# A change to a kernel

A Trainium2 kernel in Tile. Each change is traced through the code before it is run; then its result is given, and at the end why.

## The inputs

From the reference program:

~~~python
kernel_name = 'mk_gnn_preln_d1_gnn_r32_7f1e64'
_drawn_inputs = setup_inputs
def setup_inputs(seed: int=0):
    np.random.seed(seed)
    _w = jnp.asarray
    def _rec_inputs():
        import jax
        import jax.numpy as jnp
        _gk = jax.random.key(seed)
        x = -0.0003929 + 0.9999 * jax.random.normal(jax.random.fold_in(_gk, 1), (512, 1024), jnp.float32)
        _s = jax.random.randint(jax.random.fold_in(_gk, 2), (4096,), 0, 512, jnp.int32)
        _d = jax.random.randint(jax.random.fold_in(_gk, 3), (4096,), 0, 512, jnp.int32)
        _loop = jnp.arange(512, dtype=jnp.int32)
        src = jnp.concatenate([_s, _d, _loop])
        dst = jnp.concatenate([_d, _s, _loop])
        _o = jnp.argsort(dst, stable=True)
        src = src[_o]
        dst = dst[_o]
        return (x, src, dst)
    x, src, dst = _rec_inputs()
    def _L0_gnn_setup():
        import jax, jax.numpy as jnp
        import numpy as np
        NH, NO = (128, 384)
        N = NH + NO
        E_HH, E_OO, E_HO = (256, 1280, 512)
        E = E_HH + E_OO + E_HO
        D = 1024
        key = jax.random.key(seed)
        ks = jax.random.split(key, 12)
        w = lambda k, s: jax.random.normal(k, s, jnp.float32) * 0.02
        return {'n_f': jax.random.normal(ks[0], (N, D), jnp.float32), 'W_hh': w(ks[1], (2 * D, D)), 'b_hh': jnp.zeros((D,), jnp.float32), 'W_oo': w(ks[2], (2 * D, D)), 'b_oo': jnp.zeros((D,), jnp.float32), 'W_ho': w(ks[3], (2 * D, D)), 'b_ho': jnp.zeros((D,), jnp.float32), 'W_a': w(ks[4], (D, 1)), 'b_a': jnp.zeros((1,), jnp.float32), 'W_hn': w(ks[5], (2 * D, D)), 'b_hn': jnp.zeros((D,), jnp.float32), 'W_on': w(ks[6], (2 * D, D)), 'b_on': jnp.zeros((D,), jnp.float32), 'edge_src': jax.random.randint(ks[7], (E,), 0, N, jnp.int32), 'edge_dst': jax.random.randint(ks[8], (E,), 0, N, jnp.int32)}
    _L0_gnn_all = _L0_gnn_setup()
    _L0_gnn_in = {k: v for k, v in _L0_gnn_all.items() if k in ('W_hh', 'b_hh', 'W_oo', 'b_oo', 'W_ho', 'b_ho', 'W_a', 'b_a', 'W_hn', 'b_hn', 'W_on', 'b_on')}
    del _L0_gnn_all
    return {'x': x, 'src': src, 'dst': dst, 'L0_gnn_W_hh': _L0_gnn_in['W_hh'], 'L0_gnn_b_hh': _L0_gnn_in['b_hh'], 'L0_gnn_W_oo': _L0_gnn_in['W_oo'], 'L0_gnn_b_oo': _L0_gnn_in['b_oo'], 'L0_gnn_W_ho': _L0_gnn_in['W_ho'], 'L0_gnn_b_ho': _L0_gnn_in['b_ho'], 'L0_gnn_W_a': _L0_gnn_in['W_a'], 'L0_gnn_b_a': _L0_gnn_in['b_a'], 'L0_gnn_W_hn': _L0_gnn_in['W_hn'], 'L0_gnn_b_hn': _L0_gnn_in['b_hn'], 'L0_gnn_W_on': _L0_gnn_in['W_on'], 'L0_gnn_b_on': _L0_gnn_in['b_on']}
def setup_inputs(seed=0):
    import zlib
    import numpy as np
    out = dict(_drawn_inputs(seed))
    spreads = {'L0_gnn_b_hh': (0.0, 2.0),
     'L0_gnn_b_oo': (0.0, 2.0),
     'L0_gnn_b_ho': (0.0, 0.8),
     'L0_gnn_b_hn': (0.0, 0.1),
     'L0_gnn_b_on': (0.0, 0.1)}
    factors = {'L0_gnn_W_hh': 8.0, 'L0_gnn_W_oo': 8.0, 'L0_gnn_W_ho': 6.667, 'L0_gnn_W_a': 6.285}
    for name, (base, spread) in spreads.items():
        noise = np.random.default_rng([zlib.crc32(name.encode()), seed]).standard_normal(out[name].shape)
        drawn = base * np.exp(spread * noise) if base else spread * noise
        out[name] = jnp.asarray(drawn.astype(out[name].dtype))
    for name, factor in factors.items():
        out[name] = (out[name] * factor).astype(out[name].dtype)
    return out
~~~

## The kernel

This version passes the check below.

~~~python
from contextlib import ExitStack
import concourse.bass as bass
import concourse.tile as tile
from concourse import bass_isa, mybir
from concourse._compat import with_exitstack
from concourse.masks import make_identity
F32 = mybir.dt.float32
F32R = mybir.dt.float32r
BF16 = mybir.dt.bfloat16
F16 = mybir.dt.float16
I32 = mybir.dt.int32
AF = mybir.ActivationFunctionType
ALU = mybir.AluOpType
AX = mybir.AxisListType
PSUM = bass.MemoryType.PSUM
LOW = -1.0e38
EPS = 1e-5
def layernorm_relu(nc, pool, xt, out, tag):
    P, D = xt.shape
    st = pool.tile([P, 2, 6], F32, name=f"{tag}_st")
    for c in range(2):
        nc.vector.bn_stats(out=st[:, c], in_=xt[:, c * (D // 2):(c + 1) * (D // 2)])
    mv = pool.tile([P, 2], F32, name=f"{tag}_mv")
    nc.vector.bn_aggr(out=mv, in_=st)
    v = pool.tile([P, 4], F32, name=f"{tag}_rs")
    nc.vector.tensor_scalar(v[:, 0:1], mv[:, 1:2], EPS, None, op0=ALU.add)
    nc.scalar.activation(v[:, 3:4], v[:, 0:1], AF.Sqrt)
    nc.vector.reciprocal(v[:, 1:2], v[:, 3:4])
    nc.vector.tensor_tensor(v[:, 2:3], v[:, 1:2], v[:, 1:2], ALU.mult)
    nc.vector.tensor_scalar(v[:, 2:3], v[:, 2:3], v[:, 0:1], -0.5, op0=ALU.mult, op1=ALU.mult)
    nc.vector.tensor_scalar(v[:, 2:3], v[:, 2:3], 1.5, v[:, 1:2], op0=ALU.add, op1=ALU.mult)
    nc.vector.tensor_scalar(v[:, 3:4], mv[:, 0:1], v[:, 2:3], -1.0, op0=ALU.mult, op1=ALU.mult)
    nc.scalar.activation(out, xt, AF.Relu, bias=v[:, 3:4], scale=v[:, 2:3])
def general_path(tc, x, src, dst, W, b, w_a, b_a, out, ge):
    nc = tc.nc
    N, D = x.shape
    P = 128
    KD = D // P
    MT = N // P
    NT = src.shape[0] // P
    H = 512
    NH = D // H
    types = [("hh", 0, 2), ("oo", 2, 12), ("ho", 12, NT)]
    kinds = {}
    for t, lo, hi in types:
        for j in range(lo, hi):
            kinds[j] = t
    with ExitStack() as ctx:
        cp = ctx.enter_context(tc.tile_pool(name="ge_c", bufs=1))
        wp = ctx.enter_context(tc.tile_pool(name="ge_w", bufs=1))
        wk = ctx.enter_context(tc.tile_pool(name="ge_k", bufs=2))
        ps = ctx.enter_context(tc.tile_pool(name="ge_p", bufs=2, space=PSUM))
        pa = ctx.enter_context(tc.tile_pool(name="ge_a", bufs=1, space=PSUM))
        ident = cp.tile([P, P], F32, name="ge_ident")
        make_identity(nc, ident)
        ones = cp.tile([1, P], F32, name="ge_ones")
        nc.vector.memset(ones, 1.0)
        onec = cp.tile([P, 1], F32, name="ge_onec")
        nc.vector.memset(onec, 1.0)
        iota = cp.tile([P, N], F32, name="ge_iota")
        nc.gpsimd.iota(iota, pattern=[[1, N]], base=0, channel_multiplier=0,
                       allow_small_or_imprecise_dtypes=True)
        wab = cp.tile([P, D], F32, name="ge_wa")
        nc.sync.dma_start(out=wab, in_=w_a.rearrange("d o -> o d").to_broadcast([P, D]))
        bab = cp.tile([P, 1], F32, name="ge_ba")
        nc.sync.dma_start(out=bab, in_=b_a[None, :].to_broadcast([P, 1]))
        idx = {}
        for name, ap in (("s", src), ("d", dst)):
            row_i = wk.tile([NT, P], I32, name=f"ge_{name}ri")
            nc.sync.dma_start(out=row_i, in_=ap.rearrange("(j p) -> j p", p=P))
            row = wk.tile([NT, P], F32, name=f"ge_{name}r")
            nc.vector.tensor_copy(row, row_i)
            pt = ps.tile([P, H], F32, name="ge_mm")
            nc.tensor.transpose(pt[:, :NT], row, ident[:NT, :NT])
            f = cp.tile([P, NT], F32, name=f"ge_{name}f")
            nc.vector.tensor_copy(f, pt[:, :NT])
            i = cp.tile([P, NT], I32, name=f"ge_{name}i")
            nc.vector.tensor_copy(i, f)
            idx[name] = (f, i)
        src_f, src_i = idx["s"]
        dst_f, dst_i = idx["d"]
        h = cp.tile([P, MT, D], F32, name="ge_h")
        hT = cp.tile([P, KD, N], F32, name="ge_hT")
        for m in range(MT):
            xt = wk.tile([P, D], F32, name="ge_x")
            nc.sync.dma_start(out=xt, in_=x[m * P:(m + 1) * P])
            layernorm_relu(nc, wk, xt, h[:, m], "ge")
            for k in range(KD):
                pt = ps.tile([P, H], F32, name="ge_mm")
                nc.tensor.transpose(pt[:, :P], h[:, m, k * P:(k + 1) * P], ident)
                nc.scalar.copy(hT[:, k, m * P:(m + 1) * P], pt[:, :P])
        def half_product(lhsT, w_top, bias, put, ms):
            for n in range(NH):
                wt = wp.tile([P, KD, H], F32, name="ge_wt")
                nc.sync.dma_start(
                    out=wt, in_=w_top[:, n * H:(n + 1) * H].rearrange("(k p) n -> p k n", p=P))
                if bias is not None:
                    bt = wk.tile([1, H], F32, name="ge_bt")
                    nc.sync.dma_start(out=bt, in_=bias[None, n * H:(n + 1) * H])
                for m in ms:
                    pt = ps.tile([P, H], F32, name="ge_mm")
                    for k in range(KD):
                        nc.tensor.matmul(pt, lhsT[:, k, m * P:(m + 1) * P], wt[:, k], start=(k == 0),
                                         stop=(k == KD - 1 and bias is None))
                    if bias is not None:
                        nc.tensor.matmul(pt, ones, bt, start=False, stop=True)
                    put(m, n, pt)
        tabs = {}
        for t, _, _ in types:
            for part in range(2):
                tab = tc.dram_tile([N, D], F32, name=f"ge_t_{t}{part}")
                tabs[t, part] = tab
                def put(m, n, pt, tab=tab):
                    o = wk.tile([P, H], F32, name="ge_o")
                    nc.scalar.copy(o, pt)
                    nc.scalar.dma_start(out=tab[m * P:(m + 1) * P, n * H:(n + 1) * H], in_=o)
                half_product(hT, W[t][part * D:(part + 1) * D], b[t] if part else None, put, range(MT))
        L = cp.tile([P, NT], F32, name="ge_L")
        R = cp.tile([P, N], F32, name="ge_R")
        nc.vector.memset(R, LOW)
        for j in range(NT):
            a = wk.tile([P, D], F32, name="ge_ga")
            nc.gpsimd.indirect_dma_start(out=a, out_offset=None, in_=tabs[kinds[j], 0],
                                         in_offset=bass.IndirectOffsetOnAxis(ap=src_i[:, j:j + 1], axis=0))
            c = wk.tile([P, D], F32, name="ge_gb")
            nc.gpsimd.indirect_dma_start(out=c, out_offset=None, in_=tabs[kinds[j], 1],
                                         in_offset=bass.IndirectOffsetOnAxis(ap=dst_i[:, j:j + 1], axis=0))
            nc.vector.tensor_tensor(a, a, c, ALU.add)
            nc.vector.scalar_tensor_tensor(c, a, 0.0, wab, op0=ALU.max, op1=ALU.mult,
                                           accum_out=L[:, j:j + 1])
            nc.vector.tensor_tensor(L[:, j:j + 1], L[:, j:j + 1], bab, ALU.add)
            pen = wk.tile([P, N], F32, name="ge_pen")
            nc.vector.tensor_scalar(pen, iota, dst_f[:, j:j + 1], LOW, op0=ALU.not_equal, op1=ALU.mult)
            nc.vector.scalar_tensor_tensor(R, pen, L[:, j:j + 1], R, op0=ALU.add, op1=ALU.max)
        M = cp.tile([P, N], F32, name="ge_M")
        nc.gpsimd.partition_all_reduce(M, R, P, bass_isa.ReduceOp.max)
        nc.vector.tensor_scalar(M, M, LOW / 2, None, op0=ALU.max)
        mat_ps = pa.tile([P, MT, N], F32, name="ge_mat")
        for j in range(NT):
            pen = wk.tile([P, N], F32, name="ge_pen")
            nc.vector.tensor_scalar(pen, iota, dst_f[:, j:j + 1], LOW, op0=ALU.not_equal, op1=ALU.mult)
            nc.vector.scalar_tensor_tensor(pen, pen, L[:, j:j + 1], M, op0=ALU.add, op1=ALU.subtract)
            ex = wk.tile([P, N], F32, name="ge_ex")
            nc.scalar.activation(ex, pen, AF.Exp)
            oh = wk.tile([P, N], F32, name="ge_oh")
            nc.vector.tensor_scalar(oh, iota, src_f[:, j:j + 1], None, op0=ALU.is_equal)
            for s in range(MT):
                nc.tensor.matmul(mat_ps[:, s], oh[:, s * P:(s + 1) * P], ex, start=(j == 0), stop=(j == NT - 1))
        mat = cp.tile([P, MT, N], F32, name="ge_mats")
        for s in range(MT):
            nc.vector.tensor_copy(mat[:, s], mat_ps[:, s])
        rden = cp.tile([P, MT], F32, name="ge_rden")
        for m in range(MT):
            pt = ps.tile([P, H], F32, name="ge_mm")
            for s in range(MT):
                nc.tensor.matmul(pt[:, :1], mat[:, s, m * P:(m + 1) * P], onec, start=(s == 0), stop=(s == MT - 1))
            nc.vector.tensor_scalar(rden[:, m:m + 1], pt[:, :1], 0.5, None, op0=ALU.max)
        nc.vector.reciprocal(rden, rden)
        zT = cp.tile([P, KD, N], F32, name="ge_zT")
        for k in range(KD):
            pt = ps.tile([P, H], F32, name="ge_mm")
            for s in range(MT):
                nc.tensor.matmul(pt, h[:, s, k * P:(k + 1) * P], mat[:, s], start=(s == 0), stop=(s == MT - 1))
            nc.vector.tensor_copy(zT[:, k], pt)
        top = cp.tile([P, MT, D], F32, name="ge_top")
        for t, ms in (("hn", range(0, 1)), ("on", range(1, MT))):
            def put_top(m, n, pt):
                nc.scalar.copy(top[:, m, n * H:(n + 1) * H], pt)
            half_product(hT, W[t][:D], b[t], put_top, ms)
            def put_out(m, n, pt):
                cols = slice(n * H, (n + 1) * H)
                o = wk.tile([P, H], F32, name="ge_o")
                nc.vector.scalar_tensor_tensor(o, pt, rden[:, m:m + 1], top[:, m, cols],
                                               op0=ALU.mult, op1=ALU.add)
                xt = wk.tile([P, H], F32, name="ge_xo")
                nc.sync.dma_start(out=xt, in_=x[m * P:(m + 1) * P, cols])
                nc.vector.scalar_tensor_tensor(o, o, 0.0, xt, op0=ALU.max, op1=ALU.add)
                nc.scalar.dma_start(out=out[m * P:(m + 1) * P, cols], in_=o)
            half_product(zT, W[t][D:], None, put_out, ms)
@with_exitstack
def gnn_kernel(ctx, tc, x, src, dst, W_hh, b_hh, W_oo, b_oo, W_ho, b_ho, W_a, b_a, W_hn, b_hn, W_on, b_on, out):
    W = {"hh": W_hh, "oo": W_oo, "ho": W_ho, "hn": W_hn, "on": W_on}
    b = {"hh": b_hh, "oo": b_oo, "ho": b_ho, "hn": b_hn, "on": b_on}
    general_path(tc, x, src, dst, W, b, W_a, b_a, out, None)
_INS = ["x", "src", "dst", "L0_gnn_W_hh", "L0_gnn_b_hh", "L0_gnn_W_oo", "L0_gnn_b_oo", "L0_gnn_W_ho", "L0_gnn_b_ho",
        "L0_gnn_W_a", "L0_gnn_b_a", "L0_gnn_W_hn", "L0_gnn_b_hn", "L0_gnn_W_on", "L0_gnn_b_on"]
_OUTS = [((512, 1024), "float32")]
def kernel(**inputs):
    import numpy as _np
    import concourse.bacc as _bacc
    from concourse.bass_utils import run_bass_kernel_spmd as _run
    nc = _bacc.Bacc("TRN2", target_bir_lowering=False, num_devices=1)
    arrays, args = {}, []
    for name in _INS:
        a = _np.ascontiguousarray(inputs[name])
        n = f"in_{name}_dram"
        args.append(nc.dram_tensor(n, a.shape, mybir.dt.from_np(a.dtype), kind="ExternalInput").ap())
        arrays[n] = a
    for i, (shape, dt) in enumerate(_OUTS):
        args.append(nc.dram_tensor(f"out_{i}_dram", shape, mybir.dt.from_np(_np.dtype(dt)),
                                   kind="ExternalOutput").ap())
    with tile.TileContext(nc) as tc:
        gnn_kernel(tc, *args)
    if not nc.is_finalized():
        nc.finalize()
    r = _run(nc, [arrays], core_ids=[0])
    return r.results[0]["out_0_dram"]
~~~

## The check

Each version is built for the chip and then run in the instruction-level simulator with its race detector on. The run must end, and the outputs must be finite and agree with the reference within bounds. A version can fail by a data race, a semaphore race, a deadlock, NaN or inf, wrong values, a read of memory that it has not written, or a refusal by the build. The simulator fills memory that was never written with NaN and refuses most reads of bytes that still belong to an earlier tile. Tile gives a tile its slot at its first write; tiles of one tag take their slots in the order in which the code first writes them, while other ready work may be reordered; a deadlock over slots is found when the kernel is built.

## Change 1, to the kernel above

~~~diff
--- before.py
+++ after.py
@@ -1,3 +1,4 @@
+from collections import deque
 from contextlib import ExitStack
 import concourse.bass as bass
 import concourse.tile as tile
@@ -15,6 +16,9 @@
 PSUM = bass.MemoryType.PSUM
 LOW = -1.0e38
 EPS = 1e-5
+NPIECE = 18
+RATE = 3
+POOL_MOD, POOL_SET = 2, (1,)
 def layernorm_relu(nc, pool, xt, out, tag):
     P, D = xt.shape
     st = pool.tile([P, 2, 6], F32, name=f"{tag}_st")
@@ -31,7 +35,7 @@
     nc.vector.tensor_scalar(v[:, 2:3], v[:, 2:3], 1.5, v[:, 1:2], op0=ALU.add, op1=ALU.mult)
     nc.vector.tensor_scalar(v[:, 3:4], mv[:, 0:1], v[:, 2:3], -1.0, op0=ALU.mult, op1=ALU.mult)
     nc.scalar.activation(out, xt, AF.Relu, bias=v[:, 3:4], scale=v[:, 2:3])
-def general_path(tc, x, src, dst, W, b, w_a, b_a, out, ge):
+def general_path(tc, x, src, dst, W, b, w_a, b_a, out):
     nc = tc.nc
     N, D = x.shape
     P = 128
@@ -177,11 +181,419 @@
                 nc.vector.scalar_tensor_tensor(o, o, 0.0, xt, op0=ALU.max, op1=ALU.add)
                 nc.scalar.dma_start(out=out[m * P:(m + 1) * P, cols], in_=o)
             half_product(zT, W[t][D:], None, put_out, ms)
+def fast_path(tc, x, src, dst, W, b, w_a, b_a, out):
+    nc = tc.nc
+    N, D = x.shape
+    P = 128
+    KD = D // P
+    MT = N // P
+    NT = src.shape[0] // P
+    H = 512
+    NH = D // H
+    WD = 64
+    groups = [("hh", 0, 2)] + [("oo", 2 + 5 * i, 7 + 5 * i) for i in range(2)] + \
+             [("ho", 12 + 7 * i, 19 + 7 * i) for i in range(8)]
+    NG = len(groups)
+    GM = 7
+    first = {"hh": 0, "oo": 1, "ho": 3}
+    BI = {t: i for i, t in enumerate(b)}
+    ctx = ExitStack()
+    with ctx:
+        pool = lambda name, bufs, **k: ctx.enter_context(tc.tile_pool(name=name, bufs=bufs, **k))
+        cp = pool("c", 1)
+        wp = pool("w", NPIECE)
+        rp = pool("raw", 3)
+        big = pool("big", 1)
+        pd = pool("pd", 2, space=PSUM)
+        pe = pool("pe", 4, space=PSUM)
+        pm = pool("pm", 1, space=PSUM)
+        h_tab = tc.dram_tile([N, D], F32, name="h_tab")
+        top_tab = tc.dram_tile([N, D], F32, name="top_tab")
+        dst_row = tc.dram_tile([NT, P], F16, name="dst_row")
+        a_tab = {(t, n): tc.dram_tile([N, H], F32, name=f"a_{t}{n}") for t in ("ho", "oo") for n in range(NH)}
+        lo_count = [0]
+        def split(raw, hi, lo):
+            nc.scalar.copy(hi, raw)
+            lo_count[0] += 1
+            eng = nc.gpsimd if lo_count[0] % POOL_MOD in POOL_SET else nc.vector
+            eng.tensor_tensor(lo, raw, hi.bitcast(F32), ALU.subtract)
+        def load_unit(name, rows):
+            his, los = [], []
+            for i in range(KD // 2):
+                raw = rp.tile([P, 2, H], F32, name="raw")
+                nc.sync.dma_start(out=raw, in_=rows(i))
+                hi = wp.tile([P, 2, H], F32R, name="piece")
+                lo = wp.tile([P, 2, H], F32R, name="piece")
+                split(raw, hi, lo)
+                his.append(hi)
+                los.append(lo)
+            return his, los
+        def load_w(t, part, n):
+            w = W[t][part * D:(part + 1) * D, n * H:(n + 1) * H].rearrange("(i k p) n -> i p k n", k=2, p=P)
+            return load_unit(f"{t}{part}{n}", lambda i: w[i])
+        def product(pt, lh, ll, unit, start=True, stop=True):
+            his, los = unit
+            for k in range(KD):
+                s = start and k == 0
+                nc.tensor.matmul(pt, lh(k), his[k // 2][:, k % 2], start=s, stop=False)
+                nc.tensor.matmul(pt, lh(k), los[k // 2][:, k % 2], start=False, stop=False)
+                nc.tensor.matmul(pt, ll(k), his[k // 2][:, k % 2], start=False, stop=(stop and k == KD - 1))
+        xt0 = rp.tile([P, D], F32, name="raw")
+        nc.sync.dma_start(out=xt0, in_=x[0:P])
+        rows = {}
+        for name, ap in (("d", dst), ("s", src)):
+            r = cp.tile([NT, P], I32, name=f"{name}_ri")
+            nc.scalar.dma_start(out=r, in_=ap.rearrange("(j p) -> j p", p=P))
+            rows[name] = r
+        ident = cp.tile([P, P], F32, name="ident")
+        make_identity(nc, ident)
+        unit = {}
+        unit["ho", 0, 0] = load_w("ho", 0, 0)
+        hTh = big.tile([P, KD, N], F32R, name="hTh")
+        hTl = big.tile([P, KD, N], F32R, name="hTl")
+        def ln_tile(m, xt):
+            h = rp.tile([P, D], F32, name="raw")
+            layernorm_relu(nc, cp, xt, h, f"ln{m}")
+            nc.scalar.dma_start(out=h_tab[m * P:(m + 1) * P], in_=h)
+            for c in range(2):
+                pt = pe.tile([P, 4, P], F32, name="pe")
+                for i in range(4):
+                    nc.tensor.transpose(pt[:, i], h[:, (4 * c + i) * P:(4 * c + i + 1) * P], ident)
+                hi = hTh[:, 4 * c:4 * c + 4, m * P:(m + 1) * P]
+                nc.scalar.copy(hi, pt)
+                nc.vector.tensor_tensor(hTl[:, 4 * c:4 * c + 4, m * P:(m + 1) * P], pt, hi.bitcast(F32), ALU.subtract)
+        ln_tile(0, xt0)
+        for m in range(1, MT):
+            xt = rp.tile([P, D], F32, name="raw")
+            nc.sync.dma_start(out=xt, in_=x[m * P:(m + 1) * P])
+            ln_tile(m, xt)
+        rf = {}
+        for name in ("d", "s"):
+            f = cp.tile([NT, P], F32, name=f"{name}_rf")
+            nc.vector.tensor_copy(f, rows[name])
+            rf[name] = f
+        d16 = cp.tile([NT, P], F16, name="d16")
+        nc.vector.tensor_copy(d16, rows["d"])
+        nc.scalar.dma_start(out=dst_row, in_=d16)
+        mnx = cp.tile([NT, 2], F32, name="mnx")
+        nc.vector.tensor_reduce(mnx[:, 0:1], rf["d"], axis=AX.X, op=ALU.min)
+        nc.vector.tensor_reduce(mnx[:, 1:2], rf["d"], axis=AX.X, op=ALU.max)
+        pt = pd.tile([P, 4, P], F32, name="pd")
+        nc.tensor.transpose(pt[:, 0, :NT], rf["d"], ident[:NT, :NT])
+        nc.tensor.transpose(pt[:, 1, :NT], rf["s"], ident[:NT, :NT])
+        for i in range(2):
+            nc.tensor.matmul(pt[:, 2 + i, :NT], mnx[:, i:i + 1].to_broadcast([NT, P]), ident[:NT, :NT],
+                             start=True, stop=True)
+        dst_f = cp.tile([P, NT], F32, name="dst_f")
+        nc.vector.tensor_copy(dst_f, pt[:, 0, :NT])
+        src_f = cp.tile([P, NT], F32, name="src_f")
+        nc.vector.tensor_copy(src_f, pt[:, 1, :NT])
+        src_i = cp.tile([P, NT], I32, name="src_i")
+        nc.vector.tensor_copy(src_i, src_f)
+        mm = cp.tile([P, 2, NT], F32, name="mm")
+        nc.vector.tensor_copy(mm, pt[:, 2:4, :NT])
+        base = cp.tile([P, NG], F32, name="base")
+        last = cp.tile([P, NG], F32, name="last")
+        for t, g0, ng, j0, nt in (("hh", 0, 1, 0, 2), ("oo", 1, 2, 2, 5), ("ho", 3, 8, 12, 7)):
+            v = mm[:, :, j0:j0 + ng * nt].rearrange("p a (g t) -> p a g t", t=nt)
+            nc.vector.tensor_reduce(base[:, g0:g0 + ng], v[:, 0], axis=AX.X, op=ALU.min)
+            nc.vector.tensor_reduce(last[:, g0:g0 + ng], v[:, 1], axis=AX.X, op=ALU.max)
+        nc.vector.tensor_scalar(base, base, float(N - WD), None, op0=ALU.min)
+        nc.vector.tensor_tensor(last, last, base, ALU.subtract)
+        flag = cp.tile([P, 1], F32, name="flag")
+        nc.vector.tensor_reduce(flag, last, axis=AX.X, op=ALU.max)
+        nc.vector.tensor_scalar(flag, flag, float(WD), None, op0=ALU.is_ge)
+        ints = cp.tile([1, NG + 1], I32, name="ints")
+        nc.vector.tensor_copy(ints[:, :NG], base[0:1])
+        nc.vector.tensor_copy(ints[:, NG:NG + 1], flag[0:1])
+        flag_d = tc.dram_tile([1, 1], I32, name="flag_d")
+        nc.scalar.dma_start(out=flag_d, in_=ints[:, NG:NG + 1])
+        regs = [nc.values_load(ints[0:1, g:g + 1], engines=[mybir.EngineType.DVE, mybir.EngineType.Activation],
+                               min_val=0, max_val=N - WD,
+                               skip_runtime_bounds_check_because="the value is clamped to its range on chip")
+                for g in range(NG)]
+        rel = cp.tile([P, NT], F32, name="rel")
+        for g, (t, j0, j1) in enumerate(groups):
+            nc.vector.tensor_scalar(rel[:, j0:j1], dst_f[:, j0:j1], base[:, g:g + 1], None, op0=ALU.subtract)
+        iota = cp.tile([P, WD], F32, name="iota")
+        nc.gpsimd.iota(iota, pattern=[[1, WD]], base=0, channel_multiplier=0, allow_small_or_imprecise_dtypes=True)
+        iota_n = cp.tile([P, N], F16, name="iota_n")
+        nc.gpsimd.iota(iota_n, pattern=[[1, N]], base=0, channel_multiplier=0, allow_small_or_imprecise_dtypes=True)
+        pmod = cp.tile([P, 1], F32, name="pmod")
+        nc.gpsimd.iota(pmod, pattern=[[0, 1]], base=0, channel_multiplier=1, allow_small_or_imprecise_dtypes=True)
+        over = cp.tile([P, 1], F32, name="over")
+        nc.vector.tensor_scalar(over, pmod, float(WD), -float(WD), op0=ALU.is_ge, op1=ALU.mult)
+        nc.vector.tensor_tensor(pmod, pmod, over, ALU.add)
+        pwin = cp.tile([P, NG], F32, name="pwin")
+        nc.vector.tensor_scalar(pwin, base, pmod, None, op0=ALU.add)
+        wab = cp.tile([P, D], F32, name="wab")
+        nc.scalar.dma_start(out=wab, in_=w_a.rearrange("d o -> o d").to_broadcast([P, D]))
+        bab = cp.tile([P, 1], F32, name="bab")
+        nc.scalar.dma_start(out=bab, in_=b_a[None, :].to_broadcast([P, 1]))
+        NB = len(b)
+        braw = rp.tile([NB, D], F32, name="raw")
+        for t, i in BI.items():
+            nc.scalar.dma_start(out=braw[i:i + 1], in_=b[t][None, :])
+        bhl = cp.tile([WD, D], F32R, name="bhl")
+        nc.vector.memset(bhl.bitcast(F32), 0.0)
+        nc.scalar.copy(bhl[0:NB], braw)
+        nc.vector.tensor_tensor(bhl[32:32 + NB], braw, bhl[0:NB].bitcast(F32), ALU.subtract)
+        row32 = cp.tile([WD, 1], F32, name="row32")
+        nc.vector.tensor_scalar(row32, pmod[0:WD], 32.0, -32.0, op0=ALU.is_ge, op1=ALU.mult)
+        nc.vector.tensor_tensor(row32, row32, pmod[0:WD], ALU.add)
+        sel = cp.tile([WD, NB, P], F32R, name="sel")
+        for i in range(NB):
+            nc.vector.tensor_scalar(sel[:, i], row32.to_broadcast([WD, P]), float(i), None, op0=ALU.is_equal)
+        def add_bias(pt, t, n, M=P, start=True, stop=False):
+            nc.tensor.matmul(pt, sel[:, BI[t], :M], bhl[:, n * H:(n + 1) * H], start=start, stop=stop)
+        M_row = cp.tile([P, N], F32, name="M_row")
+        nc.vector.memset(M_row, LOW / 2)
+        mat = cp.tile([P, MT, N], F32, name="mat")
+        nc.gpsimd.memset(mat, 0.0)
+        L = cp.tile([P, NH, NT], F32, name="L")
+        ectx = ExitStack()
+        with ectx:
+            epool = lambda name, bufs: ectx.enter_context(tc.tile_pool(name=name, bufs=bufs))
+            ap_ = epool("A", 6)
+            bp = epool("B", 8)
+            hwp = epool("hw", 1)
+            op = epool("o", 2)
+            sp = epool("s", 1)
+            qp = epool("q", 4)
+            def window_product(t, n, g0, ng, bw):
+                M = ng * WD
+                lt = []
+                for s, hT in enumerate((hTh, hTl)):
+                    w = hwp.tile([P, KD, P], F32R, name=f"hw{s}")
+                    for i in range(ng):
+                        nc.scalar.copy(w[:, :, i * WD:(i + 1) * WD],
+                                       hT[:, :, bass.ds(regs[g0 + i], WD)].bitcast(F32))
+                    lt.append(w)
+                pt = pd.tile([P, H], F32, name="pd")
+                add_bias(pt[:M], t, n, M)
+                product(pt[:M], lambda k: lt[0][:, k, :M], lambda k: lt[1][:, k, :M], unit[t, 1, n], start=False)
+                for i in range(ng):
+                    w = bp.tile([P, H], F32R, name="bw")
+                    a, c = slice(i * WD, (i + 1) * WD), slice((1 - i) * WD, (2 - i) * WD)
+                    nc.scalar.copy(w[a], pt[a])
+                    nc.vector.tensor_tensor(w[c], pt[a], w[a].bitcast(F32), ALU.subtract)
+                    bw[g0 + i, n] = w
+            def table_product(t, n, m):
+                pt = pd.tile([P, H], F32, name="pd")
+                product(pt, lambda k: hTh[:, k, m * P:(m + 1) * P], lambda k: hTl[:, k, m * P:(m + 1) * P],
+                        unit[t, 0, n])
+                o = ap_.tile([P, H], F32, name="A")
+                nc.scalar.copy(o, pt)
+                nc.sync.dma_start(out=a_tab[t, n][m * P:(m + 1) * P], in_=o)
+            bw = {}
+            ohT = {}
+            def onehot_T(g):
+                t, j0, j1 = groups[g]
+                nt = j1 - j0
+                r = op.tile([P, GM * P], F16, name="dstb")
+                nc.sync.dma_start(out=r[:, :nt * P], in_=dst_row[j0:j1].rearrange("(o j) p -> o (j p)", o=1)
+                                  .to_broadcast([P, nt * P]))
+                o = op.tile([P, GM * P], F32R, name="ohT")
+                nc.gpsimd.tensor_scalar(o[:, :nt * P], r[:, :nt * P], pwin[:, g:g + 1], None, op0=ALU.is_equal)
+                ohT[g] = o
+            def edge_half(g, j, n):
+                t, j0, j1 = groups[g]
+                if j == j0:
+                    onehot_T(g)
+                pt = pe.tile([P, H], F32, name="pe")
+                w = ohT[g][:, (j - j0) * P:(j - j0 + 1) * P]
+                if t == "hh":
+                    e = slice(j * P, (j + 1) * P)
+                    product(pt, lambda k: hs[0][k // 4][:, k % 4, e], lambda k: hs[1][k // 4][:, k % 4, e],
+                            unit["hh", 0, n], stop=False)
+                    nc.tensor.matmul(pt, w, bw[g, n], start=False, stop=True)
+                else:
+                    a = ap_.tile([P, H], F32, name="A")
+                    nc.gpsimd.indirect_dma_start(
+                        out=a, out_offset=None, in_=a_tab[t, n],
+                        in_offset=bass.IndirectOffsetOnAxis(ap=src_i[:, j:j + 1], axis=0))
+                    nc.tensor.matmul(pt, w, bw[g, n], start=True, stop=True)
+                    nc.vector.tensor_tensor(pt, pt, a, ALU.add)
+                nc.vector.scalar_tensor_tensor(pt, pt, 0.0, wab[:, n * H:(n + 1) * H], op0=ALU.max, op1=ALU.mult,
+                                               accum_out=L[:, n, j:j + 1])
+            def finish(g):
+                t, j0, j1 = groups[g]
+                nt = j1 - j0
+                win = bass.ds(regs[g], WD)
+                Lg = sp.tile([P, GM], F32, name="Lg")
+                nc.vector.scalar_tensor_tensor(Lg[:, :nt], L[:, 0, j0:j1], bab, L[:, 1, j0:j1], op0=ALU.add, op1=ALU.add)
+                pen = sp.tile([P, GM, WD], F32, name="pen", bufs=2)
+                for j in range(j0, j1):
+                    nc.gpsimd.tensor_scalar(pen[:, j - j0], iota, rel[:, j:j + 1], 1.0, op0=ALU.is_equal, op1=ALU.subtract)
+                T = sp.tile([P, GM, WD], F32, name="T", bufs=2)
+                nc.vector.scalar_tensor_tensor(T[:, :nt], pen[:, :nt], -LOW, Lg[:, :nt, None].to_broadcast([P, nt, WD]),
+                                               op0=ALU.mult, op1=ALU.add)
+                mx = sp.tile([P, WD], F32, name="mx")
+                nc.vector.tensor_reduce(mx, T[:, :nt].rearrange("p t w -> p w t"), axis=AX.X, op=ALU.max)
+                mg = sp.tile([P, WD], F32, name="mg")
+                nc.gpsimd.partition_all_reduce(mg, mx, P, bass_isa.ReduceOp.max)
+                nc.vector.tensor_tensor(mg, mg, M_row[:, win], ALU.max)
+                fac = sp.tile([P, WD], F32, name="fac")
+                nc.vector.tensor_tensor(fac, M_row[:, win], mg, ALU.subtract)
+                nc.scalar.activation(fac, fac, AF.Exp)
+                nc.vector.tensor_copy(M_row[:, win], mg)
+                nc.vector.tensor_tensor(T[:, :nt], T[:, :nt], mg[:, None, :].to_broadcast([P, nt, WD]), ALU.subtract)
+                nc.scalar.activation(T[:, :nt], T[:, :nt], AF.Exp)
+                parts = sp.tile([P, GM, 3, WD], BF16, name="parts")
+                nc.scalar.copy(parts[:, :nt, 0], T[:, :nt])
+                nc.vector.tensor_tensor(T[:, :nt], T[:, :nt], parts[:, :nt, 0], ALU.subtract)
+                nc.scalar.copy(parts[:, :nt, 1], T[:, :nt])
+                nc.vector.tensor_tensor(parts[:, :nt, 2], T[:, :nt], parts[:, :nt, 1], ALU.subtract)
+                oh = []
+                for j in range(j0, j1):
+                    o = qp.tile([P, N], BF16, name="oh", bufs=GM)
+                    nc.vector.tensor_scalar(o, iota_n, src_f[:, j:j + 1], None, op0=ALU.is_equal)
+                    oh.append(o)
+                pt = pm.tile([P, MT, 4 * WD], F32, name="pm")
+                for s in range(MT):
+                    for i in range(nt):
+                        nc.tensor.matmul(pt[:, s, :3 * WD], oh[i][:, s * P:(s + 1) * P],
+                                         parts[:, i].rearrange("p k w -> p (k w)"), start=(i == 0), stop=(i == nt - 1))
+                mw = mat[:, :, win]
+                nc.vector.tensor_tensor(mw, mw, fac[:, None, :].to_broadcast([P, MT, WD]), ALU.mult)
+                for i in range(3):
+                    nc.vector.tensor_tensor(mw, mw, pt[:, :, i * WD:(i + 1) * WD], ALU.add)
+            queue = deque()
+            def work(k):
+                for _ in range(min(k, len(queue))):
+                    queue.popleft()()
+            def push(g, n):
+                t, j0, j1 = groups[g]
+                for j in range(j0, j1):
+                    queue.append(lambda g=g, j=j, n=n: edge_half(g, j, n))
+                if n == NH - 1:
+                    queue.append(lambda g=g: finish(g))
+            plan = [("ho", 0, 0), ("ho", 1, 0), ("ho", 0, 1), ("ho", 1, 1), ("oo", 0, 0), ("oo", 0, 1),
+                    ("oo", 1, 0), ("oo", 1, 1), ("hh", 1, 0), ("hh", 0, 0), ("hh", 1, 1), ("hh", 0, 1),
+                    ("hn", 0, 0), ("on", 0, 0), ("hn", 0, 1), ("on", 0, 1)]
+            for i, (t, part, n) in enumerate(plan):
+                if i + 1 < len(plan):
+                    unit[plan[i + 1]] = load_w(*plan[i + 1])
+                if i == 4:
+                    hsrc = []
+                    for j in range(2):
+                        hg = rp.tile([P, D], F32, name="raw")
+                        nc.gpsimd.indirect_dma_start(
+                            out=hg, out_offset=None, in_=h_tab,
+                            in_offset=bass.IndirectOffsetOnAxis(ap=src_i[:, j:j + 1], axis=0))
+                        hsrc.append(hg)
+                    hs = ([], [])
+                    for c in range(2):
+                        for s in range(2):
+                            hs[s].append(wp.tile([P, 4, 2 * P], F32R, name="piece"))
+                        for j in range(2):
+                            pt = pe.tile([P, 4, P], F32, name="pe")
+                            for k in range(4):
+                                nc.tensor.transpose(pt[:, k], hsrc[j][:, (4 * c + k) * P:(4 * c + k + 1) * P], ident)
+                            hi = hs[0][c][:, :, j * P:(j + 1) * P]
+                            nc.scalar.copy(hi, pt)
+                            nc.vector.tensor_tensor(hs[1][c][:, :, j * P:(j + 1) * P], pt, hi.bitcast(F32), ALU.subtract)
+                if t in ("hn", "on"):
+                    for m in (range(0, 1) if t == "hn" else range(1, MT)):
+                        pt = pd.tile([P, H], F32, name="pd")
+                        add_bias(pt, t, n)
+                        product(pt, lambda k: hTh[:, k, m * P:(m + 1) * P], lambda k: hTl[:, k, m * P:(m + 1) * P],
+                                unit[t, 0, n], start=False)
+                        o = ap_.tile([P, H], F32, name="A")
+                        nc.scalar.copy(o, pt)
+                        nc.sync.dma_start(out=top_tab[m * P:(m + 1) * P, n * H:(n + 1) * H], in_=o)
+                        work(RATE)
+                elif t == "hh" and part == 0:
+                    push(0, n)
+                    work(RATE)
+                elif part == 0:
+                    for m in range(MT):
+                        table_product(t, n, m)
+                        work(RATE)
+                else:
+                    ng = sum(1 for g in groups if g[0] == t)
+                    for g0 in range(0, ng, 2):
+                        c = min(2, ng - g0)
+                        window_product(t, n, first[t] + g0, c, bw)
+                        for i in range(c):
+                            if t != "hh":
+                                push(first[t] + g0 + i, n)
+                        work(RATE)
+            work(len(queue))
+        fp = ctx.enter_context(tc.tile_pool(name="f", bufs=3))
+        mp = ctx.enter_context(tc.tile_pool(name="m", bufs=1))
+        hu = load_unit("h", lambda i: h_tab[i * P:(i + 1) * P].rearrange("p (k n) -> p k n", k=2))
+        bot = {}
+        for n in range(NH):
+            for t in ("hn", "on"):
+                bot[t, n] = load_w(t, 1, n)
+        matr = ([], [])
+        for s in range(MT):
+            hi = mp.tile([P, N], F32R, name=f"mh{s}")
+            lo = mp.tile([P, N], F32R, name=f"ml{s}")
+            nc.scalar.copy(hi, mat[:, s])
+            nc.vector.tensor_tensor(lo, mat[:, s], hi.bitcast(F32), ALU.subtract)
+            matr[0].append(hi)
+            matr[1].append(lo)
+        onec = cp.tile([P, 1], F32, name="onec")
+        nc.vector.memset(onec, 1.0)
+        rden = cp.tile([P, MT], F32, name="rden")
+        pt = pm.tile([P, MT, 2], F32, name="pm")
+        for m in range(MT):
+            for s in range(MT):
+                nc.tensor.matmul(pt[:, m, :1], mat[:, s, m * P:(m + 1) * P], onec, start=(s == 0), stop=(s == MT - 1))
+        nc.vector.tensor_scalar(rden, pt[:, :, 0], 0.5, None, op0=ALU.max)
+        nc.vector.reciprocal(rden, rden)
+        zTh = big.tile([P, KD, N], F32R, name="hTh")
+        zTl = big.tile([P, KD, N], F32R, name="hTl")
+        for k in range(KD):
+            pt = pd.tile([P, H], F32, name="pd")
+            cols = slice((k % 4) * P, (k % 4 + 1) * P)
+            for s in range(MT):
+                hh, hl = hu[0][s][:, k // 4, cols], hu[1][s][:, k // 4, cols]
+                nc.tensor.matmul(pt, hh, matr[0][s], start=(s == 0), stop=False)
+                nc.tensor.matmul(pt, hh, matr[1][s], start=False, stop=False)
+                nc.tensor.matmul(pt, hl, matr[0][s], start=False, stop=(s == MT - 1))
+            nc.scalar.copy(zTh[:, k], pt)
+            nc.vector.tensor_tensor(zTl[:, k], pt, zTh[:, k].bitcast(F32), ALU.subtract)
+        def end(m, n, pt):
+            cols = slice(n * H, (n + 1) * H)
+            tt = fp.tile([P, H], F32, name="tt")
+            nc.sync.dma_start(out=tt, in_=top_tab[m * P:(m + 1) * P, cols])
+            xt = fp.tile([P, H], F32, name="xt")
+            nc.sync.dma_start(out=xt, in_=x[m * P:(m + 1) * P, cols])
+            nc.vector.scalar_tensor_tensor(tt, pt, rden[:, m:m + 1], tt, op0=ALU.mult, op1=ALU.add)
+            nc.vector.scalar_tensor_tensor(tt, tt, 0.0, xt, op0=ALU.max, op1=ALU.add)
+            nc.sync.dma_start(out=out[m * P:(m + 1) * P, cols], in_=tt)
+        pts = [pe.tile([P, H], F32, name="pe") for _ in range(MT)]
+        for k in range(KD):
+            for m in range(MT):
+                his, los = bot["hn" if m == 0 else "on", 0]
+                zh, zl = zTh[:, k, m * P:(m + 1) * P], zTl[:, k, m * P:(m + 1) * P]
+                nc.tensor.matmul(pts[m], zh, his[k // 2][:, k % 2], start=(k == 0), stop=False)
+                nc.tensor.matmul(pts[m], zh, los[k // 2][:, k % 2], start=False, stop=False)
+                nc.tensor.matmul(pts[m], zl, his[k // 2][:, k % 2], start=False, stop=(k == KD - 1))
+        for m in range(MT):
+            end(m, 0, pts[m])
+        for m in range(MT):
+            pt = pd.tile([P, H], F32, name="pd")
+            product(pt, lambda k: zTh[:, k, m * P:(m + 1) * P], lambda k: zTl[:, k, m * P:(m + 1) * P],
+                    bot["hn" if m == 0 else "on", 1])
+            end(m, 1, pt)
+    return flag_d
 @with_exitstack
 def gnn_kernel(ctx, tc, x, src, dst, W_hh, b_hh, W_oo, b_oo, W_ho, b_ho, W_a, b_a, W_hn, b_hn, W_on, b_on, out):
     W = {"hh": W_hh, "oo": W_oo, "ho": W_ho, "hn": W_hn, "on": W_on}
     b = {"hh": b_hh, "oo": b_oo, "ho": b_ho, "hn": b_hn, "on": b_on}
-    general_path(tc, x, src, dst, W, b, W_a, b_a, out, None)
+    flag_d = fast_path(tc, x, src, dst, W, b, W_a, b_a, out)
+    nc = tc.nc
+    fc = ctx.enter_context(tc.tile_pool(name="flag", bufs=1))
+    fl = fc.tile([1, 1], I32, name="fl")
+    nc.sync.dma_start(out=fl, in_=flag_d)
+    wide = nc.values_load(fl[0:1, 0:1], min_val=0, max_val=1,
+                          skip_runtime_bounds_check_because="the value is a comparison's")
+    with tc.If(wide != 0):
+        general_path(tc, x, src, dst, W, b, W_a, b_a, out)
 _INS = ["x", "src", "dst", "L0_gnn_W_hh", "L0_gnn_b_hh", "L0_gnn_W_oo", "L0_gnn_b_oo", "L0_gnn_W_ho", "L0_gnn_b_ho",
         "L0_gnn_W_a", "L0_gnn_b_a", "L0_gnn_W_hn", "L0_gnn_b_hn", "L0_gnn_W_on", "L0_gnn_b_on"]
 _OUTS = [((512, 1024), "float32")]
~~~

### Trace

1. Hunks in order.
- Hunk 1 imports `deque`.
- Hunk 2 adds `NPIECE = 18`, `RATE = 3`, `POOL_MOD`, `POOL_SET`.
- Hunk 3 drops the unused `ge` argument.
- Hunk 4 adds `fast_path`: SBUF pools `c`, `w` (tag `piece`, 18 slots), `raw` (3), `big`, the edge pools `A` (6), `B` (8), `hw`, `o`, `s`, `q`, then `f`, `m`; PSUM pools `pd`, `pe`, `pm`; float32r hi/lo operands; register-offset windows. `gnn_kernel` runs `general_path` under `tc.If(wide != 0)`.

2. Shapes. E = 8704, so NT = 68, MT = 4, KD = 8. Groups cover j 0–2, 2–7, 7–12 and 12–68 in eight sevens; NG = 11. PSUM: `pd` 2 banks, `pe` 4, `pm` `[P, 4, 256]` fp32 = 4 KiB = 2 banks; 8 of 8, all released when `ctx` closes before `general_path`.

3. SBUF per partition in the edge phase. `piece` 18 × 4 = 72 KiB; `raw` 12; `big` 32; `c`: `wab` 4, `bhl` 4, `sel` 2.5, `M_row` 2, `mat` 8, `iota_n` 1, small tiles about 6, together 27.5. Edge pools: `A` 12, `bw` 16, `hw` 8, `dstb` 3.5, `ohT` 7, `pen` 3.5, `T` 3.5, `parts` 2.6, small 1, `oh` 7, together 64. Total about 207.5 KiB. The Trainium skill, "SBUF — State Buffer", gives about 208 KiB usable, so bytes are needed. Large pools: 73728 + 12288 + 32768 = 118784. Edge: 12288 + 16384 + 8192 + 3584 + 7168 + 3584 + 3584 + 2688 + 800 + 7168 = 65440. `c`: 4096 + 4096 + 2560 + 2048 + 8192 + 1024 = 22016; index rows 4 × 512 + 256 + `ident` 512 = 2816; four `[P, 68]` tiles 1152, `mm` and `L` 1088, `iota` 256, layernorm tiles about 512, scalars about 512: 28352. Sum 212576 against about 212,800. It fits by about 250 bytes if padding is 32 bytes a partition; a narrow margin.

4. Tag `raw`, 3 slots. `xt0` holds one slot until `ln_tile(0)`. The four `load_w` raws rotate through the other two, each freed by `split`, which needs only free `piece` slots. `h` then takes a slot beside `xt0`. At i = 4 the two `hsrc` hold two slots, and the raws of ("oo",0,1) written earlier are freed once their pieces exist. No cycle here.

5. Tag `piece`, 18 slots, 8 per unit. Steps 0–3: current unit 8 plus next 8 = 16. At i = 4 the order is load ("oo",0,1), then four `hs` pieces. Unit ("oo",0,0) is still live, since its readers `table_product` come later in step 4. That asks 8 + 8 + 4 = 20 against 18. Does it cycle? `hs[0][0]`, `hs[1][0]` take slots 17 and 18. `hs[0][1]` must wait for a release of an ("oo",0,0) piece, which comes after `table_product("oo", 0, 3)`, since every m reads every piece.

6. What does `table_product("oo", 0, m)` need? A `pd` slot and, for `nc.scalar.copy(o, pt)`, an `A` slot. Tag `pd` is independent of `hs`. Tag `A` is written in code order, interleaved with the gathers `a` of `edge_half` issued by `work(RATE)`. Each `a` is freed by `tensor_tensor(pt, pt, a, ALU.add)`, which needs a `pe` tile written by its matmul.

7. Tag `pe` order at step 4: four transpose tiles (c0j0, c0j1, c1j0, c1j1), then the edge tiles. c0j0 and c0j1 drain into the two granted pieces. c1j0 and c1j1 stay held, as `nc.scalar.copy(hi, pt)` waits for `hs[0][1]`. Two `pe` slots remain for edges, which rotate if their other inputs are ready. The queue at this point holds ("ho", n = 0) edges: 56 pushed in step 1, 12 drained in each of steps 1, 2, 3 by issue, so 36 drained by count of step 3, and step 4 issues items 36–47 (groups 8 and 9). Their `bw[g, 0]` were written in step 1. So the table products can finish, and this 20-against-18 point resolves by reordering.

8. Tag `bw`, 8 slots. Step 1 writes `bw[3..10, 0]`, all 8 slots. Step 3 writes `bw[3..10, 1]`, each needing a release of an n = 0 tile, which comes after that group's 7 edges. Issued before step 3: 24 edges, groups 3, 4, 5 complete and 3 of group 6. Window 0 of step 3 takes two freed slots; `work` brings 27. Window 1 writes `bw[5,1]` in the third freed slot; `bw[6,1]` needs group 6 complete, edge 28, issued after it. Window 2 needs groups 7, 8 (edges up to 42), window 3 groups 9, 10 (edges up to 56).

9. Can those later edges run ahead? Their `pe` and `A` tiles come in code order. Window 2's `pd` tile is held until edge 42; window 3's until edge 56. With `pd` at 2 slots, windows 2 and 3 occupy both. Edges 37–39 are issued after `table_product("oo", 0, 0)`, whose `o = ap_.tile(..., name="A")` precedes their gathers in tag `A`. That `o` is first written by `nc.scalar.copy(o, pt)`, and its `pt` is a `pd` tile that follows windows 2 and 3 in tag order.

10. The cycle. Window 2 frees its `pd` only after writing `bw[7,1]` and `bw[8,1]`, the fifth and sixth new tiles. `bw[7,1]` needs group 7 done (edge 35, issued in step 3, available). `bw[8,1]` needs group 8 done, edges 36–42. Edge 37's gather `a` is first written after the `A` tile of `table_product("oo", 0, 0)`. That tile waits on a `pd` slot. The two slots hold window 2 (waiting on `bw[8,1]`) and window 3 (waiting on `bw[9,1]`, edge 49). Neither is released. Drain count check: step 1 has four `work(3)` calls, step 2 four, step 3 four: 36, and edge 36 is the first of group 8. The waits close on themselves on every schedule.

11. Remaining places, briefly. `window_product` reads `pt[a]` from PSUM and `w[a]` from SBUF and writes `w[c]` in another half; one PSUM input only. `finish` uses `start=(i == 0)` for s = 0 and 1 in one bank, but group s ends before s + 1 starts, so only bits are cleared. `bhl` is written through `memset(bhl.bitcast(F32))` and then consumed as float32r; whether the builder accepts that is not decided by the printed lines, and the Trainium skill does not say. `split` on GpSimd touches SBUF only. `base` is clamped to 448, so windows stay within 512.

12. Weighing. The slot cycle of step 10 through `bw`, `pd` and `A` is certain given tag-ordered first writes and would be found at scheduling during the build. A refusal for space (step 3) or for a float32r operand is possible and could come earlier, but neither follows from the printed lines. The forecast is a deadlock over slots.

Verdict before the run: it deadlocks (chance of passing: 10 in 100).

### Result

The version deadlocked.

~~~text
DeadlockException: Deadlock detected!
Tile pen_2489 (needed by I-2490, InstTensorScalarPtr from kernel.py::427) is waiting for a slot of tag 'pen' (without tag= or offset=, a tile's tag is its name) of pool 's' (bufs=2); all of that tag's slots are held by pen_2004, pen_2220.
Tile oh_2246 (needed by I-2247, InstTensorScalarPtr from kernel.py::450) is waiting for a slot of tag 'oh' (without tag= or offset=, a tile's tag is its name) of pool 'q' (bufs=7); all of that tag's slots are held by oh_2030, oh_2032, oh_2034, oh_2036, oh_2038, oh_2040, oh_2042.
Tile pd_1402 (needed by I-1403, InstMatmult from kernel.py::238) is waiting for a slot of tag 'pd' (without tag= or offset=, a tile's tag is its name) of pool 'pd' (bufs=2); all of that tag's slots are held by pd_1216, pd_1278.
Tile ohT_1676 (needed by I-1677, InstTensorScalarPtr from kernel.py::397) is waiting for a slot of tag 'ohT' (without tag= or offset=, a tile's tag is its name) of pool 'o' (bufs=2); all of that tag's slots are held by ohT_1328, ohT_1536.
Tile dstb_2077 (needed by I-2078, InstDMACopy from kernel.py::394) is waiting for a slot of tag 'dstb' (without tag= or offset=, a tile's tag is its name) of pool 'o' (bufs=2); all of that tag's slots are held by dstb_1674, dstb_1790.
Tile bw_1245 (needed by I-1246, InstTensorCopy from kernel.py::378) is waiting for a slot of tag 'bw' (without tag= or offset=, a tile's tag is its name) of pool 'B' (bufs=8); all of that tag's slots are held by bw_1114, bw_1117, bw_1176, bw_1179, bw_1242, bw_725, bw_788, bw_791.
Tile hw0_1964 (needed by I-1965, InstTensorCopy from kernel.py::369) is waiting for a slot of tag 'hw0' (without tag= or offset=, a tile's tag is its name) of pool 'hw' (bufs=1); all of that tag's slots are held by hw0_1878.
Tile hw1_1967 (needed by I-1968, InstTensorCopy from kernel.py::369) is waiting for a slot of tag 'hw1' (without tag= or offset=, a tile's tag is its name) of pool 'hw' (bufs=1); all of that tag's slots are held by hw1_1881.
[cut]
~~~

## Trying a fix

Step 10 found this: `pd_1216`, `pd_1278` are its windows 2 and 3; `bw_1245` is its `bw[8,1]`, waiting on `bw_725`; `pd_1402` is the first "oo" table product. The message is cut. `RATE = 3` drains too few edges; 11 calls must cover 56, also serving later `piece` waits.

~~~diff
--- before.py
+++ after.py
@@ -18,5 +18,5 @@
 EPS = 1e-5
 NPIECE = 18
-RATE = 3
+RATE = 6
 POOL_MOD, POOL_SET = 2, (1,)
 def layernorm_relu(nc, pool, xt, out, tag):
~~~

Before window 3 of ("ho", 1, 1), 11 calls allow 66 items, covering all 56 n = 0 edges. By step 5 of the plan, 120 items, every "ho" item, are issued; the two hh n = 0 edges follow in step 9, before `unit["hh", 1, 1]` needs their pieces. A rate of 5 would leave those edges behind later `A` tiles. SBUF totals stay unchanged. A hidden numerical fault or race remains possible, but a pass is likely. Chance of passing: 80 in 100.

The patched version passed the check.

The patched version passed, not run on a chip: the build no longer deadlocks, and the outputs agree. It cures the fault: the edges that read the full tag `bw` are now issued before the first "oo" table product writes its `A` tile. "11 calls must cover 56" is too strict: the twelfth call's edges still precede the table product's `A` tile, so 12 calls suffice there. "Before `unit["hh", 1, 1]` needs their pieces" is false: `load_w` for that unit stands at the top of step 9, ahead of the two hh edges. `hs` and `unit["hh", 0, 0]` hold 12 of the 18 `piece` slots, so the last two of its eight pieces wait for those edges. The edges can run ahead of them because they write no `piece`, `raw` or `A` tile. The queue empties by plan step 11, giving up edge work between the "hn" and "on" products. Draining before each `window_product` is another place, not tried here.

## Why change 1 failed

The deciding rule comes from the check's description: tiles of one tag are first written in code order. A reader that would free a full tag therefore cannot pass a tile written earlier in one of its own tags. `general_path` has no work queue: each loop turn of its edge loop reads its two gathers before the next turn's, so no reader was deferred behind a blocked producer.

On a chip. The build stops while the instructions are being ordered, so no program exists and nothing reaches a chip.

The trace in hindsight. Steps 9 and 10 decided it.

Step 7 is false in "So the table products can finish": `table_product("oo", 0, 0)` never gets a `pd` slot, as step 10 shows. For the same reason "this 20-against-18 point resolves by reordering" is false in this version. Its "items 36–47" is right when counted from 0; they are edges 37–48 in the numbering of steps 8–10, which counts from 1.

The patched version has the same footprint, the same `memset(bhl.bitcast(F32))` and the same 20 `piece` tiles against 18 slots. That settles the doubts of steps 3, 5 and 11 for the build and the simulator; the chip is not run.

To carry over. Where a work queue, or any other order of the code, puts the readers of a full tag after a producer that waits for its slots, list every tile that is first written ahead of those readers in the tags they use, and check that none of them waits, directly or through other tiles, on a slot held by a producer blocked on the full tag.
